# Input LayerNorm reciprocal square root on GpSimd: Newton iterations replaced by an elementwise power against a constant tile

A Trainium2 kernel in raw Bass for eight cores, reviewed for correctness before it was run.

## The reference

~~~python
import numpy as np
import jax
import jax.numpy as jnp
def _softmax(x, axis=-1):
    return jax.nn.softmax(x, axis=axis)
def _gelu(x):
    return jax.nn.gelu(x, approximate=True)
def _silu(x):
    return jax.nn.silu(x)
def _sigmoid(x):
    return jax.nn.sigmoid(x)
def _layernorm(x, axis=-1, eps=1e-5):
    m = jnp.mean(x, axis=axis, keepdims=True)
    v = jnp.var(x, axis=axis, keepdims=True)
    return (x - m) / jnp.sqrt(v + eps)
def _scatter_add(tgt, idx, src, axis=0):
    return tgt.at[idx].add(src)
def _segment_sum(src, seg, n):
    return jax.ops.segment_sum(src, seg, n)
kernel_name = 'mk_sandwich_d1_jaxref_1024_9f6f2f'
def setup_inputs(seed: int = 0):
    np.random.seed(seed)
    _w = jnp.asarray
    def _L0_attn_setup():
        import jax, jax.numpy as jnp
        import numpy as np
        GROUP = 64
        MAX_REL = 32
        def _silu(x):
            return x * jax.nn.sigmoid(x)
        def _ln(x, w, b, eps=1e-05):
            m = x.mean(-1, keepdims=True)
            v = ((x - m) ** 2).mean(-1, keepdims=True)
            return (x - m) / jnp.sqrt(v + eps) * w + b
        def _rope(x):
            n, d = (x.shape[-2], x.shape[-1])
            half = d // 2
            pos = jnp.arange(n, dtype=x.dtype)
            inv_freq = 10000.0 ** (-jnp.arange(half, dtype=x.dtype) / half)
            sinusoid = pos[:, None] * inv_freq[None, :]
            sin, cos = (jnp.sin(sinusoid), jnp.cos(sinusoid))
            x1, x2 = (x[..., :half], x[..., half:])
            return jnp.concatenate([x1 * cos - x2 * sin, x2 * cos + x1 * sin], axis=-1)
        key = jax.random.key(seed)
        ks = jax.random.split(key, 8)
        B, N, D, QK, H = (4, 4096, 1024, 256, 2048)
        s = 0.02
        return {'x': jax.random.normal(ks[0], (B, N, D), dtype=jnp.float32), 'ln1_w': jnp.ones((D,), jnp.float32), 'ln1_b': jnp.zeros((D,), jnp.float32), 'Wqk': jax.random.normal(ks[1], (QK, D), jnp.float32) * s, 'bqk': jnp.zeros((QK,), jnp.float32), 'Wv': jax.random.normal(ks[2], (H, D), jnp.float32) * s, 'bv': jnp.zeros((H,), jnp.float32), 'Wg': jax.random.normal(ks[3], (H, D), jnp.float32) * s, 'bg': jnp.zeros((H,), jnp.float32), 'Wo': jax.random.normal(ks[4], (D, H), jnp.float32) * s, 'bo': jnp.zeros((D,), jnp.float32), 'ln2_w': jnp.ones((D,), jnp.float32), 'ln2_b': jnp.zeros((D,), jnp.float32), 'gamma': jax.random.normal(ks[5], (4, QK), jnp.float32) * 0.02, 'beta': jnp.zeros((4, QK), jnp.float32), 'pos_emb': jax.random.normal(ks[6], (2 * MAX_REL + 1,), jnp.float32)}
    _L0_attn_in = _L0_attn_setup()
    def _L0_ffn_setup():
        import jax, jax.numpy as jnp
        import numpy as np
        BITS = 8
        LORA_RANK = 16
        LORA_ALPHA = 32
        SCALING = LORA_ALPHA / LORA_RANK
        def fake_quant_weight(w, bits=BITS):
            qmax = 2.0 ** (bits - 1) - 1
            scale = jnp.max(jnp.abs(w)) / qmax
            wq = jnp.clip(jnp.round(w / scale), -qmax - 1, qmax) * scale
            return w + jax.lax.stop_gradient(wq - w)
        def qat_lora_linear(x, W, b, A, B):
            Wq = fake_quant_weight(W)
            base = jnp.einsum('bsi,oi->bso', x, Wq) + b
            lora = jnp.einsum('bsr,or->bso', jnp.einsum('bsi,ri->bsr', x, A), B)
            return base + SCALING * lora
        key = jax.random.key(seed)
        ks = jax.random.split(key, 9)
        d, f = (1024, 4096)
        s_in = 1.0 / np.sqrt(d)
        s_ff = 1.0 / np.sqrt(f)
        return {'hidden_states': jax.random.normal(ks[0], (4, 2048, d), jnp.float32), 'W_fc': jax.random.normal(ks[1], (f, d), jnp.float32) * s_in, 'b_fc': jnp.zeros((f,), jnp.float32), 'A_fc': jax.random.normal(ks[2], (LORA_RANK, d), jnp.float32) * s_in, 'B_fc': jnp.zeros((f, LORA_RANK), jnp.float32), 'W_proj': jax.random.normal(ks[3], (d, f), jnp.float32) * s_ff, 'b_proj': jnp.zeros((d,), jnp.float32), 'A_proj': jax.random.normal(ks[4], (LORA_RANK, f), jnp.float32) * s_ff, 'B_proj': jnp.zeros((d, LORA_RANK), jnp.float32)}
    _L0_ffn_in = _L0_ffn_setup()
    _d = {
        "L0_attn_x": _L0_attn_in["x"],
        "L0_attn_ln1_w": _L0_attn_in["ln1_w"],
        "L0_attn_ln1_b": _L0_attn_in["ln1_b"],
        "L0_attn_Wqk": _L0_attn_in["Wqk"],
        "L0_attn_bqk": _L0_attn_in["bqk"],
        "L0_attn_Wv": _L0_attn_in["Wv"],
        "L0_attn_bv": _L0_attn_in["bv"],
        "L0_attn_Wg": _L0_attn_in["Wg"],
        "L0_attn_bg": _L0_attn_in["bg"],
        "L0_attn_Wo": _L0_attn_in["Wo"],
        "L0_attn_bo": _L0_attn_in["bo"],
        "L0_attn_ln2_w": _L0_attn_in["ln2_w"],
        "L0_attn_ln2_b": _L0_attn_in["ln2_b"],
        "L0_attn_gamma": _L0_attn_in["gamma"],
        "L0_attn_beta": _L0_attn_in["beta"],
        "L0_attn_pos_emb": _L0_attn_in["pos_emb"],
        "L0_ffn_W_fc": _L0_ffn_in["W_fc"],
        "L0_ffn_b_fc": _L0_ffn_in["b_fc"],
        "L0_ffn_A_fc": _L0_ffn_in["A_fc"],
        "L0_ffn_B_fc": _L0_ffn_in["B_fc"],
        "L0_ffn_W_proj": _L0_ffn_in["W_proj"],
        "L0_ffn_b_proj": _L0_ffn_in["b_proj"],
        "L0_ffn_A_proj": _L0_ffn_in["A_proj"],
        "L0_ffn_B_proj": _L0_ffn_in["B_proj"],
    }
    _x0 = _d["L0_attn_x"]
    _d["L0_attn_x"] = jax.random.normal(jax.random.fold_in(jax.random.key(seed), 1), (8, 2048, 1024), dtype=_x0.dtype)
    del _x0
    return _d
def reference(L0_attn_x, L0_attn_ln1_w, L0_attn_ln1_b, L0_attn_Wqk, L0_attn_bqk, L0_attn_Wv, L0_attn_bv, L0_attn_Wg, L0_attn_bg, L0_attn_Wo, L0_attn_bo, L0_attn_ln2_w, L0_attn_ln2_b, L0_attn_gamma, L0_attn_beta, L0_attn_pos_emb, L0_ffn_W_fc, L0_ffn_b_fc, L0_ffn_A_fc, L0_ffn_B_fc, L0_ffn_W_proj, L0_ffn_b_proj, L0_ffn_A_proj, L0_ffn_B_proj):
    def _L0_attn_ref(x, ln1_w, ln1_b, Wqk, bqk, Wv, bv, Wg, bg, Wo, bo, ln2_w, ln2_b, gamma, beta, pos_emb):
        import jax, jax.numpy as jnp
        import numpy as np
        GROUP = 64
        MAX_REL = 32
        def _silu(x):
            return x * jax.nn.sigmoid(x)
        def _ln(x, w, b, eps=1e-05):
            m = x.mean(-1, keepdims=True)
            v = ((x - m) ** 2).mean(-1, keepdims=True)
            return (x - m) / jnp.sqrt(v + eps) * w + b
        def _rope(x):
            n, d = (x.shape[-2], x.shape[-1])
            half = d // 2
            pos = jnp.arange(n, dtype=x.dtype)
            inv_freq = 10000.0 ** (-jnp.arange(half, dtype=x.dtype) / half)
            sinusoid = pos[:, None] * inv_freq[None, :]
            sin, cos = (jnp.sin(sinusoid), jnp.cos(sinusoid))
            x1, x2 = (x[..., :half], x[..., half:])
            return jnp.concatenate([x1 * cos - x2 * sin, x2 * cos + x1 * sin], axis=-1)
        b, n, d = x.shape
        G = GROUP
        x = _ln(x, ln1_w, ln1_b)
        qk = _silu(x @ Wqk.T + bqk)
        v = _silu(x @ Wv.T + bv)
        heads = qk[..., None, :] * gamma + beta
        quad_q, lin_q, quad_k, lin_k = (heads[..., i, :] for i in range(4))
        quad_q, lin_q, quad_k, lin_k = map(_rope, (quad_q, lin_q, quad_k, lin_k))
        g = n // G
        rs = lambda t: t.reshape(b, g, G, t.shape[-1])
        qq, lq, qkk, lk, vg = map(rs, (quad_q, lin_q, quad_k, lin_k, v))
        idx = jnp.arange(G)
        dist = jnp.clip(jnp.abs(idx[:, None] - idx[None, :]), 0, MAX_REL)
        bias = pos_emb[dist]
        quad_att = jnp.einsum('bgid,bgjd->bgij', qq, qkk) / G + bias
        attn = jax.nn.relu(quad_att) ** 2
        quad_out = jnp.einsum('bgij,bgje->bgie', attn, vg)
        lin_kv = jnp.einsum('bgnd,bgne->bde', lk, vg) / n
        lin_out = jnp.einsum('bgnd,bde->bgne', lq, lin_kv)
        qo = quad_out.reshape(b, n, -1)
        lo = lin_out.reshape(b, n, -1)
        gate = _silu(x @ Wg.T + bg)
        out = gate * (qo + lo)
        out = out @ Wo.T + bo
        return _ln(out, ln2_w, ln2_b)
    def _L0_ffn_ref(hidden_states, W_fc, b_fc, A_fc, B_fc, W_proj, b_proj, A_proj, B_proj):
        import jax, jax.numpy as jnp
        import numpy as np
        BITS = 8
        LORA_RANK = 16
        LORA_ALPHA = 32
        SCALING = LORA_ALPHA / LORA_RANK
        def fake_quant_weight(w, bits=BITS):
            qmax = 2.0 ** (bits - 1) - 1
            scale = jnp.max(jnp.abs(w)) / qmax
            wq = jnp.clip(jnp.round(w / scale), -qmax - 1, qmax) * scale
            return w + jax.lax.stop_gradient(wq - w)
        def qat_lora_linear(x, W, b, A, B):
            Wq = fake_quant_weight(W)
            base = jnp.einsum('bsi,oi->bso', x, Wq) + b
            lora = jnp.einsum('bsr,or->bso', jnp.einsum('bsi,ri->bsr', x, A), B)
            return base + SCALING * lora
        h = qat_lora_linear(hidden_states, W_fc, b_fc, A_fc, B_fc)
        h = jax.nn.gelu(h, approximate=False)
        h = qat_lora_linear(h, W_proj, b_proj, A_proj, B_proj)
        return h
    x = L0_attn_x
    x = x + _layernorm(_L0_attn_ref(_layernorm(x, axis=-1), L0_attn_ln1_w, L0_attn_ln1_b, L0_attn_Wqk, L0_attn_bqk, L0_attn_Wv, L0_attn_bv, L0_attn_Wg, L0_attn_bg, L0_attn_Wo, L0_attn_bo, L0_attn_ln2_w, L0_attn_ln2_b, L0_attn_gamma, L0_attn_beta, L0_attn_pos_emb), axis=-1)
    x = x + _layernorm(_L0_ffn_ref(_layernorm(x, axis=-1), L0_ffn_W_fc, L0_ffn_b_fc, L0_ffn_A_fc, L0_ffn_B_fc, L0_ffn_W_proj, L0_ffn_b_proj, L0_ffn_A_proj, L0_ffn_B_proj), axis=-1)
    return x
~~~

## The kernel before

This version passed the check below.

Parts that the change does not touch are left out, as marked.

~~~python
import math
import numpy as np
import concourse.bass as bass
import concourse.mybir as mybir
from concourse.bass_utils import run_bass_kernel_spmd
F32 = mybir.dt.float32
BF16 = mybir.dt.bfloat16
I32 = mybir.dt.int32
AX = mybir.AxisListType.X
AF = mybir.ActivationFunctionType
OP = mybir.AluOpType
NCORES = 8
T = 2048
D = 1024
DQK = 256
E = 2048
FF = 4096
G = 64
NT = T // 128
ND = D // 128
NF = FF // 128
EPS = 1e-5
PI = math.pi
INV2PI = 1.0 / (2.0 * PI)
PI_LO = float(np.nextafter(np.float32(np.pi), np.float32(0.0)))
LORA_SCALING = 2.0
MAGIC = float(1.5 * 2 ** 23)
RSQRT_BITS = float(0x5f3759df)
PORD = list(range(16, 20)) + list(range(24, 32)) + list(range(16)) + \
    list(range(20, 24))
HEAD_ORDER = (3, 0, 2, 1)
def proj_after(o1):
    return o1 >= 4 and o1 % 3 != 0
NP1 = sum(proj_after(o) for o in range(NF))
class Count:
    def __init__(self):
        self.n = 0
    def up(self):
        self.n += 1
        return 1
def build_nc():
    nc = bass.Bass("TRN2", target_bir_lowering=False)
    dr = lambda name, shape, dt, kind: nc.dram_tensor(name, shape, dt, kind=kind).ap()
    x_h = dr("x", [T, D], F32, "ExternalInput")
    wqk_h = dr("wqk", [128, 8 * DQK], F32, "ExternalInput")
    wv_h = dr("wv", [4, 128, 8 * 512], F32, "ExternalInput")
    wg_h = dr("wg", [4, 128, 8 * 512], F32, "ExternalInput")
    wo_h = dr("wo", [4, 128, 4 * D], F32, "ExternalInput")
    wfc_h = dr("wfc", [NF, 128, D], F32, "ExternalInput")
    wpj_h = dr("wpj", [NF, 128, D], F32, "ExternalInput")
    afc_h = dr("afc", [128, 8 * 32], F32, "ExternalInput")
    bfct_h = dr("bfct", [128, 2048], F32, "ExternalInput")
    apj_h = dr("apj", [128, NF * 32], F32, "ExternalInput")
    bpj_h = dr("bpj", [128, D], F32, "ExternalInput")
    bv_h = dr("bv", [2, 1024], F32, "ExternalInput")
    bo_h = dr("bo", [1, D], F32, "ExternalInput")
    cols_h = dr("cols", [128, 146], F32, "ExternalInput")
    ln2w_h = dr("ln2wr", [128, D], F32, "ExternalInput")
    ln2b_h = dr("ln2br", [128, D], F32, "ExternalInput")
    ident_h = dr("identb", [128, 256], BF16, "ExternalInput")
    out_h = dr("out", [T, D], F32, "ExternalOutput")
    scr_q = nc.dram_tensor("scr_q", [2, 128], F32, kind="Internal").ap()
    x2_scr = nc.dram_tensor("scr_x2", [T, D], BF16, kind="Internal").ap()
    KB = 1024
    RU = 16512
    RW = RU + 64 * KB
    RY = RW + 64 * KB
    RX = RY + 32 * KB
    RS = RX + 16 * KB
    RC = RS + 16 * KB
    def at(name, cols, dt, offset):
        return nc.alloc_sbuf_tensor_at(name, [128, cols], dt, offset=offset)
    U = at("U", 32768, BF16, RU)
    H = at("H", 32768, BF16, RU)
    TAB = at("TAB", 32768, BF16, RU)
    ZX = at("ZX", 32768, BF16, RU)
    ANG = at("ANG", 16384, F32, RU)
    TABv = TAB[:, :].rearrange("p (k s c) -> p k s c", k=4, s=16)
    ANGv = ANG[:, :].rearrange("p (k s c) -> p k s c", k=4, s=8)
    TURN = ANGv[:, :, 2, :]
    RND = ANGv[:, :, 3, :]
    M1 = TABv[:, 0:2, 15, :]
    M2 = TABv[:, 2:4, 15, :]
    def u_at(k, ei):
        return U[:, (k * 16 + ei) * 512:(k * 16 + ei + 1) * 512]
    def zx_at(t):
        i = t % 8
        o = ((i // 2) * 16 + 11 + 2 * (i % 2)) * 512
        return ZX[:, o:o + 1024]
    V = at("V", 8192, BF16, RW)
    WA = at("WA", 4096, BF16, RW + 16 * KB)
    WC = at("WC", 4096, BF16, RW + 24 * KB)
    LKT = at("LKT", 4096, BF16, RW + 32 * KB)
    WB = at("WB", 4096, BF16, RW + 40 * KB)
    LQ = at("LQ", 4096, BF16, RW + 48 * KB)
    ATT = at("ATT", 2048, BF16, RW + 56 * KB)
    LINKV = at("LINKV", 1024, BF16, RW + 60 * KB)
    WQK = at("WQK", 2048, BF16, RW + 60 * KB)
    XB = at("XB", 3 * 1024, BF16, RW)
    ZT = at("ZT", 2 * 1024, BF16, RW + 6 * KB)
    OL = at("OL", 1024, BF16, RW + 10 * KB)
    Z2 = at("Z2", 2 * 1024, BF16, RW + 12 * KB)
    WF = WB
    WPJ = at("WPJ", 32 * 1024, BF16, RW)
    WPX = at("WPX", 4 * 1024, BF16, RX)
    WOX = at("WOX", 8 * 1024, BF16, RX)
    def wpj_at(f):
        if 20 <= f < 24:
            return WPX[:, (f - 20) * 1024:(f - 19) * 1024]
        return WPJ[:, f * 1024:(f + 1) * 1024]
    def wo_at(ei):
        if ei < 8:
            return WOX[:, ei * 1024:(ei + 1) * 1024]
        w = WC if ei < 12 else WA
        return w[:, (ei % 4) * 1024:(ei % 4 + 1) * 1024]
    Y = at("Y", 16384, BF16, RY)
    OUT = at("OUT", 2 * 1024, F32, RY)
    X2T = at("X2T", 2 * 1024, BF16, RY + 8 * KB)
    def y_at(h, c, lo, n):
        o = (h * 8 + c) * 1024 + lo
        return Y[:, o:o + n]
    QK = at("QK", 2 * 1024, BF16, RX)
    UB = at("UB", 2 * 1024, BF16, RX + 4 * KB)
    LKF = at("LKF", 1024, BF16, RX + 8 * KB)
    QQ = at("QQ", 1024, BF16, RX + 10 * KB)
    QKK = at("QKK", 1024, BF16, RX + 12 * KB)
    SQ = at("SQ", 256, F32, RX + 14 * KB)
    BPJ = at("BPJ", 1024, BF16, RX + 8 * KB)
    APJ = at("APJ", 1024, BF16, RX + 10 * KB)
    BPJF = at("BPJF", 1024, F32, RX + 12 * KB)
    STG = at("STG", 4 * 1024, F32, RS)
    def stg_at(n):
        return STG[:, (n % 4) * 1024:(n % 4 + 1) * 1024]
    pos = [RC]
    def const(name, cols, dt):
        size = cols * (4 if dt == F32 else 2)
        t = at(name, cols, dt, pos[0])
        pos[0] += (size + 31) // 32 * 32
        return t
    LN2W = const("LN2W", D, BF16)
    LN2B = const("LN2B", D, BF16)
    T1 = const("T1", 1024, BF16)
    BRW = const("BRW", 1024, BF16)
    BFCT = const("BFCT", 2048, BF16)
    AFC = const("AFC", 256, BF16)
    IDON = const("IDON", 256, BF16)
    IDENT = IDON[:, 0:128]
    ONES = IDON[:, 128:256]
    COLS = const("COLS", 146, F32)
    LN1W = COLS[:, 0:8]
    LN1B = COLS[:, 8:16]
    GAMT = COLS[:, 16:24]
    BETT = COLS[:, 24:32]
    BQK = COLS[:, 32:34]
    BGC = COLS[:, 34:50]
    BFCC = COLS[:, 50:82]
    BIAS64 = COLS[:, 82:146]
    PIDX = const("PIDX", 1, F32)
    FREQ = const("FREQ", 1, F32)
    HPI = const("HPI", 1, F32)
    EPSC = const("EPSC", 1, F32)
    E16 = const("E16", 1, F32)
    NE16 = const("NE16", 1, F32)
    PSC = const("PSC", 1, F32)
    ST6 = const("ST6", 4 * 12, F32)
    MV = const("MV", 2 * 8, F32)
    VR = const("VR", 2 * 4, F32)
    RV = const("RV", 2 * 4, F32)
    LA = const("LA", 2 * 4, F32)
    LB = const("LB", 2 * 4, F32)
    NM = const("NM", 2 * 4, F32)
    RY0 = const("RY0", 2 * 4, F32)
    RT = const("RT", 2 * 4, F32)
    RYI = RY0.bitcast(I32)
    VRI = VR.bitcast(I32)
    MXP = const("MXP", 64, F32)
    MXC = const("MXC", 2, F32)
    QS = const("QS", 8, F32)
    QS2 = const("QS2", 8, F32)
    FSC = at("FSC", 2 * 128, F32, RC + 4 * KB)
    T2P = at("T2P", 1024, BF16, RC)
    PP = [nc.alloc_psum_tensor("PP%d" % i, [128, 1024], F32) for i in range(4)]
    def bank(b):
        return PP[b // 2][:, (b % 2) * 512:(b % 2 + 1) * 512]
    sm = nc.alloc_semaphore
    ld_s = sm("ld_consts")
    brw_s = sm("ld_v_bias")
    bo_s = sm("ld_out_bias")
    ln2_s = sm("ld_ln2")
    lor_s = sm("ld_lora1")
    late_s = sm("ld_lora2")
    stg_s = [sm("staged%d" % i) for i in range(4)]
    wqk_s = sm("ld_wqk")
    wv_s = [sm("ld_wv%d" % i) for i in range(4)]
    wg_s = [sm("ld_wg%d" % i) for i in range(4)]
    wo_s = sm("ld_wo")
    qsc_s = [sm("max_moved0"), sm("max_moved1")]
    xb_s = [sm("x_again%d" % i) for i in range(3)]
    st_s = [sm("x2_stored%d" % i) for i in range(3)]
    x2l_s = [sm("x2_tile0"), sm("x2_tile1")]
    ot_s = [sm("out_stored0"), sm("out_stored1")]
    idx_s = sm("iotas")
    pv = sm("pool_step")
    rs_s = sm("rsqrt_done")
    ms_s = sm("memsets")
    yTmm_s = sm("yT_mm")
    qkmm_s = sm("qk_mm")
    vmm_s = sm("v_mm")
    gmm_s = sm("gate_mm")
    lktmm_s = sm("lkT_mm")
    scmm_s = sm("score_mm")
    lkvmm_s = sm("linkv_mm")
    pamm_s = sm("att_out_mm")
    womm_s = sm("wo_tile_mm")
    y2mm_s = sm("y2T_mm")
    t1mm_s = sm("lora1_mm")
    fmm_s = sm("ffn1_mm")
    t2mm_s = sm("lora2_mm")
    f2mm_s = sm("ffn2_mm")
    freq_s = sm("freqs")
    lns_s = sm("ln_sqrt")
    ab_s = sm("ln_bias")
    yev_s = sm("yT_out")
    tab_s = sm("sincos")
    qkev_s = sm("qk_out")
    vev_s = sm("v_out")
    gev_s = sm("gate_out")
    ub_s = sm("head_affine")
    lkvev_s = sm("linkv_out")
    zev_s = sm("attn_ln_out")
    olnev_s = sm("outer_ln_out")
    z2ev_s = sm("z2_out")
    y2ev_s = sm("y2T_out")
    t1ev_s = sm("lora1_out")
    hev_s = sm("h_out")
    t2ev_s = sm("lora2_out")
    bpj_s = sm("bpj_scaled")
    ofin_s = sm("ffn_ln_out")
    dv = sm("dve_step")
    tabr_s = sm("angles")
    guess_s = sm("rsqrt_guess")
    lnv_s = sm("ln_var")
    lnb_s = sm("ln_coefs")
    zdone_s = sm("z_tile")
    rope_s = sm("rope_done")
    lkev_s = sm("lkT_out")
    att_s = sm("att_done")
    gt_s = sm("gated")
    mx_s = sm("w_tile_max")
    mxs_s = sm("w_max")
    qs_s = sm("scales")
    x2_s = sm("x2_ready")
    q1_s = sm("wfc_quant")
    q2_s = sm("wpj_quant")
    out_s = sm("out_tile")
    with nc.Block() as block:
        @block.sync
        def _(sp):
            for n in range(NT):
                if n >= 4:
                    sp.wait_ge(zdone_s, n - 3)
                sp.dma_start(out=stg_at(n), in_=x_h[n * 128:(n + 1) * 128, :]
                             ).then_inc(stg_s[n % 4], 16)
            for i in range(64):
                if i < 4:
                    sp.wait_ge(zdone_s, 13 + i)
                else:
                    sp.wait_ge(mx_s, i - 3)
                src = wfc_h[i] if i < 32 else wpj_h[i - 32]
                sp.dma_start(out=stg_at(i), in_=src
                             ).then_inc(stg_s[i % 4], 16)
            def spread_max(r):
                sp.wait_ge(mxs_s, r + 1)
                sp.dma_start(out=scr_q[r:r + 1, :].rearrange("o p -> p o"),
                             in_=MXC[:, r:r + 1]).then_inc(qsc_s[r], 16)
                sp.wait_ge(qsc_s[r], 16)
                sp.dma_start(out=FSC[:, r * 128:(r + 1) * 128],
                             in_=scr_q[r:r + 1, :].broadcast_to([128, 128])
                             ).then_inc(qsc_s[r], 16)
            spread_max(0)
            for o1 in range(4):
                sp.wait_ge(mx_s, 61 + o1)
                sp.dma_start(out=stg_at(o1), in_=wfc_h[o1]
                             ).then_inc(stg_s[o1 % 4], 16)
            spread_max(1)
            order = [("f", o1) for o1 in range(4)]
            for o1 in range(4, NF):
                order.append(("f", o1))
                if proj_after(o1):
                    order.append(("p", sum(proj_after(o) for o in range(o1))))
            order += [("p", i) for i in range(NP1, NF)]
            order += [("f", NF + o1) for o1 in range(NF)]
            for n in range(4, len(order)):
                kind, i = order[n - 4]
                sp.wait_ge(q1_s if kind == "f" else q2_s, i + 1)
                kind, i = order[n]
                src = wfc_h[i % NF] if kind == "f" else wpj_h[PORD[i]]
                sp.dma_start(out=stg_at(n), in_=src
                             ).then_inc(stg_s[n % 4], 16)
        @block.gpsimd
        def _(g):
            k_pv = Count()
            def rsqrt(k):
                o = (k % 2) * 4
                y = RY0[:, o:o + 4]
                r = RT[:, o:o + 4]
                g.wait_ge(guess_s, k + 1)
                for it in range(3):
                    if it:
                        g.wait_ge(pv, k_pv.n)
                    g.tensor_tensor(out=r, in0=y, in1=y, op=OP.mult
                                    ).then_inc(pv, k_pv.up())
                    g.wait_ge(pv, k_pv.n)
                    g.tensor_tensor(out=r, in0=r, in1=VR[:, o:o + 4],
                                    op=OP.mult).then_inc(pv, k_pv.up())
                    g.wait_ge(pv, k_pv.n)
                    g.tensor_scalar(out=r, in0=r, scalar1=-0.5, scalar2=1.5,
                                    op0=OP.mult, op1=OP.add
                                    ).then_inc(pv, k_pv.up())
                    g.wait_ge(pv, k_pv.n)
                    if it < 2:
                        g.tensor_tensor(out=y, in0=y, in1=r, op=OP.mult
                                        ).then_inc(pv, k_pv.up())
                    else:
                        g.tensor_tensor(out=RV[:, o:o + 4], in0=y, in1=r,
                                        op=OP.mult).then_inc(rs_s, 1)
            g.iota(PIDX[:, :], [[1, 1]], channel_multiplier=1,
                   allow_small_or_imprecise_dtypes=True).then_inc(idx_s, 1)
            g.dma_start(out=WQK[:, :], in_=wqk_h).then_inc(wqk_s, 16)
            g.memset(HPI[:, :], PI_LO / 2).then_inc(ms_s, 1)
            g.memset(EPSC[:, :], EPS).then_inc(ms_s, 1)
            for r in range(4):
                g.dma_start(out=BRW[32 * r:32 * r + 1, :],
                            in_=bv_h[r // 2:r // 2 + 1, :]
                            ).then_inc(brw_s, 16)
            g.iota(RND, [[512, 4], [1, 512]], channel_multiplier=0,
                   allow_small_or_imprecise_dtypes=True).then_inc(idx_s, 1)
            g.memset(ATT[:, :], 0.0).then_inc(ms_s, 1)
            g.wait_ge(stg_s[2], 16)
            g.dma_start(out=WA[:, :], in_=wv_h[0]).then_inc(wv_s[0], 16)
            rsqrt(0)
            g.wait_ge(stg_s[2], 32)
            g.dma_start(out=WB[:, :], in_=wg_h[0]).then_inc(wg_s[0], 16)
            rsqrt(1)
            rsqrt(2)
            g.dma_start(out=WC[:, :], in_=wg_h[1]).then_inc(wg_s[1], 16)
            rsqrt(3)
            g.dma_start(out=LN2W[:, :], in_=ln2w_h).then_inc(ln2_s, 16)
            g.dma_start(out=LN2B[:, :], in_=ln2b_h).then_inc(ln2_s, 16)
            g.dma_start(out=AFC[:, :], in_=afc_h).then_inc(lor_s, 16)
            g.dma_start(out=BFCT[:, :], in_=bfct_h).then_inc(lor_s, 16)
            g.wait_ge(vmm_s, 16)
            g.dma_start(out=WA[:, :], in_=wv_h[1]).then_inc(wv_s[1], 16)
            g.wait_ge(gmm_s, 16)
            g.dma_start(out=WB[:, :], in_=wg_h[2]).then_inc(wg_s[2], 16)
            g.wait_ge(att_s, 4)
            g.dma_start(out=WOX[:, 0:4096], in_=wo_h[0]).then_inc(wo_s, 16)
            g.dma_start(out=WOX[:, 4096:8192], in_=wo_h[1]).then_inc(wo_s, 16)
            g.wait_ge(gmm_s, 32)
            g.dma_start(out=WC[:, :], in_=wv_h[2]).then_inc(wv_s[2], 16)
            g.wait_ge(vmm_s, 32)
            g.dma_start(out=WA[:, :], in_=wg_h[3]).then_inc(wg_s[3], 16)
            g.dma_start(out=BRW[0:1, :], in_=bo_h).then_inc(bo_s, 16)
            g.dma_start(out=BRW[32:33, :], in_=bo_h).then_inc(bo_s, 16)
            g.wait_ge(gmm_s, 48)
            g.dma_start(out=WB[:, :], in_=wv_h[3]).then_inc(wv_s[3], 16)
            g.wait_ge(vmm_s, 48)
            g.dma_start(out=WC[:, :], in_=wo_h[2]).then_inc(wo_s, 16)
            g.wait_ge(gmm_s, 64)
            g.dma_start(out=WA[:, :], in_=wo_h[3]).then_inc(wo_s, 16)
            g.wait_ge(pamm_s, 64)
            for t in range(NT + 3):
                if t >= 3:
                    u = t - 3
                    g.wait_ge(x2_s, u + 1)
                    g.dma_start(out=x2_scr[u * 128:(u + 1) * 128, :],
                                in_=XB[:, (u % 3) * 1024:(u % 3 + 1) * 1024]
                                ).then_inc(st_s[u % 3], 16)
                    if t < NT:
                        g.wait_ge(z2ev_s, u + 1)
                        g.wait_ge(st_s[u % 3], 16 * (u // 3 + 1))
                if t < NT:
                    g.dma_start(out=XB[:, (t % 3) * 1024:(t % 3 + 1) * 1024],
                                in_=x_h[t * 128:(t + 1) * 128, :]
                                ).then_inc(xb_s[t % 3], 16)
            g.wait_ge(womm_s, NT)
            g.dma_start(out=APJ[:, :], in_=apj_h).then_inc(late_s, 16)
            g.dma_start(out=BPJF[:, :], in_=bpj_h).then_inc(late_s, 16)
            for i in range(3):
                g.wait_ge(st_s[i], 16 * len(range(i, NT, 3)))
            g.wait_ge(fmm_s, NF)
            for t in range(NT + 2):
                if t >= 2:
                    u = t - 2
                    g.wait_ge(out_s, u + 1)
                    g.dma_start(out=out_h[u * 128:(u + 1) * 128, :],
                                in_=OUT[:, (u % 2) * 1024:(u % 2 + 1) * 1024]
                                ).then_inc(ot_s[u % 2], 16)
                if t < NT:
                    g.dma_start(out=X2T[:, (t % 2) * 1024:(t % 2 + 1) * 1024],
                                in_=x2_scr[t * 128:(t + 1) * 128, :]
                                ).then_inc(x2l_s[t % 2], 16)
            g.wait_ge(ot_s[0], 16 * 8)
            g.wait_ge(ot_s[1], 16 * 8)
        @block.tensor
        def _(pe):
            def lk_transpose(r):
                pe.wait_ge(rope_s, 4 * r + 1)
                for c2 in range(2):
                    if r < 3:
                        pe.wait_ge(yev_s, 8 * r + 15 + c2)
                    elif c2 == 0:
                        pe.wait_ge(att_s, r)
                    else:
                        pe.wait_ge(lkev_s, 2 * r)
                    for tt in range(4):
                        m = pe.matmul(bank(6 + c2)[:, tt * 128:(tt + 1) * 128],
                                      LKF[:, c2 * 512 + tt * 128:
                                          c2 * 512 + (tt + 1) * 128],
                                      IDENT, start=True, stop=True)
                    m.then_inc(lktmm_s, 1)
            def scores(r):
                pe.wait_ge(rope_s, 4 * r + 3)
                pe.wait_ge(lkev_s, 2 * r + 1)
                for p in range(4):
                    for c2 in range(2):
                        m = pe.matmul(bank(6)[:, p * 128:(p + 1) * 128],
                                      QKK[:, c2 * 512 + p * 128:
                                          c2 * 512 + (p + 1) * 128],
                                      QQ[:, c2 * 512 + p * 128:
                                         c2 * 512 + (p + 1) * 128],
                                      start=c2 == 0, stop=c2 == 1)
                m.then_inc(scmm_s, 1)
            def v_chunk(gr, k):
                w = (WA, WA, WC, WB)[gr]
                if k == 0:
                    pe.wait_ge(wv_s[gr], 16)
                row = 64 * (gr // 2)
                col = (gr % 2) * 512
                for pr in range(2):
                    for q in range(2):
                        tt = 2 * pr + q
                        nv = 16 * gr + 4 * k + tt
                        if nv >= 4:
                            pe.wait_ge(vev_s, nv - 3)
                        if gr and k == 0 and tt < 2:
                            pe.wait_ge(lkvev_s, 2 * (gr - 1) + tt + 1)
                        rw = row + 32 * q
                        pe.matmul(bank(tt), ONES[rw:rw + 1, :],
                                  BRW[rw:rw + 1, col:col + 512],
                                  start=True, stop=False)
                    for q in range(2):
                        tt = 2 * pr + q
                        for c in range(ND):
                            m = pe.matmul(
                                bank(tt),
                                y_at(k // 2, c, (k % 2) * 512 + tt * 128, 128),
                                w[:, c * 512:(c + 1) * 512],
                                start=False, stop=c == ND - 1)
                        m.then_inc(vmm_s, 1)
            def gate_item(gr, k, e):
                w = (WB, WC, WB, WA)[gr]
                if k == 0 and e == 0:
                    pe.wait_ge(wg_s[gr], 16)
                ng = 16 * gr + 4 * k + e
                if gr == 0 and e < 2:
                    pe.wait_ge(qkev_s, 2 * k + e + 1)
                else:
                    pe.wait_ge(gev_s, ng - 1)
                for c in range(ND):
                    m = pe.matmul(
                        bank(4 + ng % 2),
                        w[:, c * 512 + e * 128:c * 512 + (e + 1) * 128],
                        y_at(k // 2, c, (k % 2) * 512, 512),
                        start=c == 0, stop=c == ND - 1)
                m.then_inc(gmm_s, 1)
            def gate_chunk(gr, k):
                for e in range(4):
                    gate_item(gr, k, e)
# ... lines 480 to 547 left out
            pe.wait_ge(ld_s, 32)
            pe.wait_ge(ms_s, 3)
            for c in range(ND):
                y_transpose(0, c)
            for k in range(4):
# ... lines 553 to 555 left out
                if k:
                    scores(k - 1)
                else:
                    pe.wait_ge(brw_s, 64)
                v_chunk(0, k)
# ... lines 561 to 601 left out
            def ffn1(h, o1):
                n = h * NF + o1
                ps = PP[(o1 + 1) % 3 if h == 0 else o1 % 3]
                pe.wait_ge(q1_s, n + 1)
                if o1 >= 3:
                    pe.wait_ge(hev_s, n - 2)
                elif h == 0:
                    pe.wait_ge(zev_s, 14 + o1)
                else:
                    pe.wait_ge(ofin_s, 5 + o1)
                for c in range(ND):
# ... lines 613 to 706 left out
            for i in range(3, 8):
                ps = PP[3 if i in (3, 7) else i - 4]
                if i == 7:
                    pe.wait_ge(t1ev_s, 2)
# ... lines 711 to 722 left out
            for i in range(8):
                ps = PP[(i + 2) % 3]
                if i < 3:
                    pe.wait_ge(hev_s, 62 + i)
                else:
                    pe.wait_ge(ofin_s, 8 + i - 2)
                for f in range(NF):
# ... lines 730 to 734 left out
        def _(a):
# ... lines 736 to 791 left out
            a.wait_ge(tabr_s, 1)
            a.wait_ge(ms_s, 2)
            a.activation(out=TABv[:, :, 9, :], in_=TURN, func=AF.Sin,
                         scale=2 * PI_LO).then_inc(tab_s, 1)
# ... lines 796 to 800 left out
            for k in range(4):
# ... lines 802 to 805 left out
                if k < 3:
# ... lines 807 to 816 left out
                    head(k, 3)
                else:
                    gate_out(0, k, 0, 4)
                    head(k, 2)
# ... lines 821 to 840 left out
            def ln_step(i):
                o = (i % 2) * 4
                lo = 0 if i < NT else i - NT + 1
                hi = min(i + 1, 3)
                a.wait_ge(lnv_s, i + 1)
                a.activation(out=LA[:, o + lo:o + hi], in_=RV[:, o + lo:o + hi],
                             func=AF.Sqrt).then_inc(lns_s, 1)
                a.wait_ge(lns_s, i + 1)
# ... lines 849 to 880 left out
            def h_out(h, o1):
                n = h * NF + o1
                a.wait_ge(fmm_s, n + 1)
                ps = PP[(o1 + 1) % 3 if h == 0 else o1 % 3]
                a.activation(out=H[:, o1 * 1024:(o1 + 1) * 1024],
                             in_=ps[:, :], func=AF.Gelu,
# ... lines 887 to 897 left out
            def final_out(t, ps):
                o = (t % 2) * 4
                a.wait_ge(lnv_s, 18 + t + 1)
                a.activation(out=LA[:, o + 3:o + 4], in_=RV[:, o:o + 1],
                             func=AF.Sqrt).then_inc(lns_s, 1)
                a.wait_ge(lnb_s, t + 1)
# ... lines 904 to 935 left out
            for t in range(8):
                if t == 4:
                    lora1_out(1)
                final_out(t, PP[t] if t < 4 else PP[3 if t == 7 else t - 4])
            for o1 in range(NF):
                h_out(1, o1)
# ... lines 942 to 945 left out
        def _(v):
# ... lines 947 to 962 left out
            def x_stats(k):
# ... lines 964 to 970 left out
                v.wait_ge(dv, k_dv.n)
                v.tensor_scalar(out=VR[:, o:o + 4], in0=mv3[:, :, 1],
                                scalar1=1.0 + EPS, scalar2=EPS * EPS,
                                op0=OP.mult, op1=OP.add
                                ).then_inc(dv, k_dv.up())
                v.wait_ge(dv, k_dv.n)
                v.tensor_scalar(out=RYI[:, o:o + 4], in0=VRI[:, o:o + 4],
                                scalar1=-0.5, scalar2=RSQRT_BITS, op0=OP.mult,
                                op1=OP.add).then_inc(guess_s, 1)
            def x_norm(k):
                par = k % 2
                o = par * 4
                v.wait_ge(rs_s, k + 1)
                if k >= 2:
                    v.wait_ge(yTmm_s, 8 * (k - 1))
                for tt in range(4):
                    m = MV[:, par * 8 + 2 * tt:par * 8 + 2 * tt + 1]
                    v.tensor_scalar(out=zx_at(4 * k + tt),
                                    in0=stg_at(4 * k + tt), scalar1=m,
                                    scalar2=RV[:, o + tt:o + tt + 1],
                                    op0=OP.subtract, op1=OP.mult
                                    ).then_inc(zdone_s, 1)
            def tables():
                v.wait_ge(idx_s, 2)
                v.wait_ge(freq_s, 1)
                v.tensor_scalar(out=TURN, in0=RND, scalar1=FREQ[:, 0:1],
                                scalar2=INV2PI, op0=OP.mult, op1=OP.mult
                                ).then_inc(dv, k_dv.up())
                v.wait_ge(dv, k_dv.n)
                v.tensor_scalar(out=RND, in0=TURN, scalar1=MAGIC,
                                scalar2=MAGIC, op0=OP.add, op1=OP.subtract
                                ).then_inc(dv, k_dv.up())
                v.wait_ge(dv, k_dv.n)
# ... lines 1004 to 1027 left out
            def rotate(r, j):
# ... lines 1029 to 1038 left out
                elif j == 2:
                    rope(r, 2, QKK[:, 0:512], QKK[:, 512:1024])
                else:
                    rope(r, 3, LQ[:, r * 512:(r + 1) * 512],
                         LQ[:, T + r * 512:T + (r + 1) * 512])
# ... lines 1044 to 1050 left out
            def attention(r):
# ... lines 1052 to 1054 left out
                for hf in range(2):
                    q = slice(64 * hf, 64 * hf + 64)
                    b3 = COLS[q, 82:146].unsqueeze(1).broadcast_to([64, 4, 64])
                    v.scalar_tensor_tensor(
                        out=sq3[q, :, :], in0=pc3[q, :, 64 * hf:64 * hf + 64],
                        scalar=1.0 / G, in1=b3, op0=OP.mult, op1=OP.add
                    ).then_inc(dv, k_dv.up())
                v.wait_ge(dv, k_dv.n)
                v.scalar_tensor_tensor(
                    out=at3[0:64, :, 0:64], in0=sq3[0:64, :, :], scalar=0.0,
                    in1=sq3[0:64, :, :], op0=OP.max, op1=OP.mult
                ).then_inc(dv, k_dv.up())
                v.scalar_tensor_tensor(
                    out=at3[64:128, :, 64:128], in0=sq3[64:128, :, :],
                    scalar=0.0, in1=sq3[64:128, :, :], op0=OP.max,
                    op1=OP.mult).then_inc(att_s, 1)
            def maxes(n):
                for _ in range(n):
# ... lines 1073 to 1085 left out
            def gated(gr, k):
                for e in range(4):
# ... lines 1088 to 1091 left out
                    v.tensor_tensor(out=u, in0=bank(6 + n % 2), in1=u,
                                    op=OP.mult).then_inc(gt_s, 1)
            def scales(r, qsl):
                v.wait_ge(qsc_s[r], 32)
# ... lines 1096 to 1101 left out
                v.tensor_single_scalar(out=qsl[:, 3:4], in_=qsl[:, 0:1],
                                       scalar=1.0 / 127.0, op=OP.mult
                                       ).then_inc(dv, k_dv.up())
                v.wait_ge(dv, k_dv.n)
                v.tensor_single_scalar(out=qsl[:, 2:3], in_=qsl[:, 1:2],
                                       scalar=127.0, op=OP.mult
                                       ).then_inc(dv, k_dv.up())
                v.tensor_tensor(out=qsl[:, 4:5], in0=qsl[:, 3:4],
                                in1=qsl[:, 3:4], op=OP.mult
                                ).then_inc(dv, k_dv.up())
                v.wait_ge(dv, k_dv.n)
                v.tensor_single_scalar(out=qsl[:, 5:6], in_=qsl[:, 2:3],
                                       scalar=LORA_SCALING, op=OP.mult
                                       ).then_inc(qs_s, 1)
                v.wait_ge(qs_s, r + 1)
            def quantise(qsl, dst, done_s):
                w = stage_wait()
                v.tensor_scalar(out=w, in0=w, scalar1=qsl[:, 2:3],
                                scalar2=MAGIC, op0=OP.mult, op1=OP.add
                                ).then_inc(dv, k_dv.up())
                v.wait_ge(dv, k_dv.n)
# ... lines 1123 to 1135 left out
            def ln_small(o, lo, hi, mv3):
                v.wait_ge(dv, k_dv.n)
                v.tensor_scalar(out=VR[:, o + lo:o + hi],
                                in0=mv3[:, lo:hi, 1], scalar1=1.0, scalar2=EPS,
                                op0=OP.mult, op1=OP.add
                                ).then_inc(dv, k_dv.up())
                v.tensor_single_scalar(out=NM[:, o + lo:o + hi],
                                       in_=mv3[:, lo:hi, 0], scalar=-1.0,
                                       op=OP.mult).then_inc(dv, k_dv.up())
                v.wait_ge(dv, k_dv.n)
                v.reciprocal(out=RV[:, o + lo:o + hi], in_=VR[:, o + lo:o + hi]
                             ).then_inc(lnv_s, 1)
            def ln_step(i):
# ... lines 1149 to 1168 left out
                if i >= 2:
# ... lines 1170 to 1176 left out
                    stats(xb[:, 0:512], xb[:, 512:1024], 2, mv3[:, 2, :])
                lo = 0 if i < NT else i - NT + 1
                ln_small(par * 4, lo, min(i + 1, 3), mv3)
            def final(t, ps):
# ... lines 1181 to 1185 left out
                v.scalar_tensor_tensor(
                    out=VR[:, o:o + 1], in0=mv[:, 1:2], scalar=QS2[:, 4:5],
                    in1=EPSC[:, :], op0=OP.mult, op1=OP.add
                ).then_inc(dv, k_dv.up())
                v.wait_ge(dv, k_dv.n)
                v.reciprocal(out=RV[:, o:o + 1], in_=VR[:, o:o + 1]
                             ).then_inc(lnv_s, 1)
                v.wait_ge(lns_s, 18 + t + 1)
                v.tensor_tensor(out=LA[:, o:o + 1], in0=LA[:, o + 3:o + 4],
                                in1=QS2[:, 3:4], op=OP.mult
                                ).then_inc(dv, k_dv.up())
                v.wait_ge(dv, k_dv.n)
                v.scalar_tensor_tensor(
                    out=LB[:, o:o + 1], in0=mv[:, 0:1], scalar=-1.0,
                    in1=LA[:, o:o + 1], op0=OP.mult, op1=OP.mult
                ).then_inc(lnb_s, 1)
            def final_add(t):
# ... lines 1203 to 1210 left out
            v.wait_ge(ld_s, 32)
            v.wait_ge(ms_s, 3)
            tables()
            v.tensor_single_scalar(out=E16[:, :], in_=PIDX[:, :], scalar=16.0,
                                   op=OP.is_equal).then_inc(dv, k_dv.up())
            v.wait_ge(dv, k_dv.n)
            v.tensor_scalar(out=NE16[:, :], in0=E16[:, :], scalar1=-1.0,
                            scalar2=1.0, op0=OP.mult, op1=OP.add
                            ).then_inc(dv, k_dv.up())
            for k in range(4):
# ... lines 1221 to 1246 left out
            for i in range(17):
                ln_step(i)
                if i == 1:
                    scales(1, QS2)
                    v.scalar_tensor_tensor(
                        out=PSC[:, :], in0=E16[:, :], scalar=QS2[:, 2:3],
                        in1=NE16[:, :], op0=OP.mult, op1=OP.add
                    ).then_inc(qs_s, 1)
            n_pj = 0
# ... lines 1256 to 1266 left out
            for t in range(8):
                final(t, PP[t] if t < 4 else PP[3 if t == 7 else t - 4])
                final_add(t)
            for o1 in range(4, NF):
# ... lines 1271 to 1339 left out
~~~

## The change

The first normalisation needs 1/sqrt of a folded variance for four token tiles at a time, without disturbing ScalarE's activation tables. The old code refined a bit-trick guess with three Newton steps on GpSimd, each step split into dependent instructions with semaphore waits between them. The new code fills a small tile `NHALF` with -0.5 once and computes `VR ** -0.5` straight into `RV` with one GpSimd `tensor_tensor`. This shortens the latency between the statistics and `x_norm`.

~~~diff
--- before.py
+++ after.py
@@ -158,8 +158,9 @@
     PIDX = const("PIDX", 1, F32)
     FREQ = const("FREQ", 1, F32)
     HPI = const("HPI", 1, F32)
     EPSC = const("EPSC", 1, F32)
+    NHALF = const("NHALF", 4, F32)
     E16 = const("E16", 1, F32)
     NE16 = const("NE16", 1, F32)
     PSC = const("PSC", 1, F32)
     ST6 = const("ST6", 4 * 12, F32)
@@ -304,27 +305,11 @@
                 o = (k % 2) * 4
                 y = RY0[:, o:o + 4]
                 r = RT[:, o:o + 4]
                 g.wait_ge(guess_s, k + 1)
-                for it in range(3):
-                    if it:
-                        g.wait_ge(pv, k_pv.n)
-                    g.tensor_tensor(out=r, in0=y, in1=y, op=OP.mult
-                                    ).then_inc(pv, k_pv.up())
-                    g.wait_ge(pv, k_pv.n)
-                    g.tensor_tensor(out=r, in0=r, in1=VR[:, o:o + 4],
-                                    op=OP.mult).then_inc(pv, k_pv.up())
-                    g.wait_ge(pv, k_pv.n)
-                    g.tensor_scalar(out=r, in0=r, scalar1=-0.5, scalar2=1.5,
-                                    op0=OP.mult, op1=OP.add
-                                    ).then_inc(pv, k_pv.up())
-                    g.wait_ge(pv, k_pv.n)
-                    if it < 2:
-                        g.tensor_tensor(out=y, in0=y, in1=r, op=OP.mult
-                                        ).then_inc(pv, k_pv.up())
-                    else:
-                        g.tensor_tensor(out=RV[:, o:o + 4], in0=y, in1=r,
-                                        op=OP.mult).then_inc(rs_s, 1)
+                if k == 0:
+                    g.wait_ge(ms_s, 4)
+                g.tensor_tensor(out=RV[:, o:o + 4], in0=VR[:, o:o + 4], in1=NHALF[:, :], op=OP.pow).then_inc(rs_s, 1)
             g.iota(PIDX[:, :], [[1, 1]], channel_multiplier=1,
                    allow_small_or_imprecise_dtypes=True).then_inc(idx_s, 1)
             g.dma_start(out=WQK[:, :], in_=wqk_h).then_inc(wqk_s, 16)
             g.memset(HPI[:, :], PI_LO / 2).then_inc(ms_s, 1)
@@ -335,8 +320,9 @@
                             ).then_inc(brw_s, 16)
             g.iota(RND, [[512, 4], [1, 512]], channel_multiplier=0,
                    allow_small_or_imprecise_dtypes=True).then_inc(idx_s, 1)
             g.memset(ATT[:, :], 0.0).then_inc(ms_s, 1)
+            g.memset(NHALF[:, :], -0.5).then_inc(ms_s, 1)
             g.wait_ge(stg_s[2], 16)
             g.dma_start(out=WA[:, :], in_=wv_h[0]).then_inc(wv_s[0], 16)
             rsqrt(0)
             g.wait_ge(stg_s[2], 32)
~~~

## The check

The check is the build for the chip, then a run in the instruction-level simulator with its race detector on. The run must end, and the outputs must be finite and agree with the reference within bounds. The ways it can end:

A. it passes
B. a data race: two accesses to the same memory (SBUF, PSUM or DRAM) that nothing orders, a PSUM bank conflict among them
C. a semaphore race: a wait that different increments can meet, or an increment or clear that is not ordered with a wait and can change what the wait sees
D. deadlock or hang: instructions wait on each other for ever, whether the build finds the cycle, the simulator stops, or the run times out
E. NaN or inf turns up in an output or on the way
F. wrong values: finite, but they differ from the reference by more than the check allows
G. a read of memory that was never written or still holds another tile's data, or an access out of bounds
H. the build refuses the kernel: no space, an operand or instruction that the hardware rules do not allow, or a check of the builder such as low-precision accumulation
I. the chip stops the program with an error

## The review, before the run

**Instruction legality (least trusted).** The new op is `g.tensor_tensor(out=RV[:, o:o + 4], in0=VR[:, o:o + 4], in1=NHALF[:, :], op=OP.pow)`. All three operands are fp32 SBUF tiles of shape [128, 4] with unit step, so shapes, dtypes and memory space are legal for GpSimd and no PSUM is involved. What no visible line proves is that `pow` is accepted in a two-tensor GpSimd instruction. The engine runs such ops as software loops on its cores, so a power is plausible there. Spending a whole constant tile instead of a scalar immediate suggests that this form was chosen for being accepted. A refusal at build remains the main risk.

**SBUF space.** `RC` = 16512 + 192 KiB = 213120.
- The constants up to and including `COLS` take 13920 bytes.
- The seven old one-column tiles take 224, `ST6` 192, `MV` 64, the seven small LayerNorm tiles 224, `MXP` 256, and `MXC`, `QS` and `QS2` 96.
- The old end is 213120 + 14976 = 228096. `NHALF` takes 16 bytes padded to 32, so the new end is 228128.
- The partition holds 229376 bytes, so it fits.
- The fixed overlays `FSC` (`RC + 4 * KB`) and `T2P` (`RC`) lie over `T1` and `LN2W`, which come before the insertion and do not move.

**`ms_s` counts.** The increments come from GpSimd in the order HPI, EPSC, ATT, NHALF, four in total. The old thresholds keep their meaning: `a.wait_ge(ms_s, 2)` covers HPI and EPSC, and `v.wait_ge(ms_s, 3)` and `pe.wait_ge(ms_s, 3)` cover those plus ATT. Waiting for a prefix of one engine's increments already occurred in the passing version (2 of 3). The new `g.wait_ge(ms_s, 4)` needs all four, so it covers NHALF. Its increment precedes the wait on the same queue, so it cannot block. NHALF is never rewritten, so waiting only at `k == 0` is enough.

**`VR`.** DVE writes it, waits on `dv`, then issues the guess op that increments `guess_s`. GpSimd waits `guess_s >= k + 1` before reading, so the write is ordered before the read. The half used at k is rewritten at k + 2. The read now sits in the very instruction that increments `rs_s`, so the existing `v.wait_ge(rs_s, k + 1)` in `x_norm` covers it as before.

**`RV`.** GpSimd writes once per k with `rs_s`, four increments in total, and `x_norm(k)` waits for k + 1. Reuse of the half at k + 2 is gated by `guess_s >= k + 3`, the same edge as in the old version. Later DVE writes to `RV` in the other LayerNorms are unchanged.

**`RY0`, `RT`, `pv`.** The guess op still writes `RYI`, but nothing reads it now. It remains useful as the carrier of `guess_s`. Its rewrite at k + 2 is still behind the `rs_s` handshake. `RT`, `pv` and `k_pv` are idle, and GpSimd was the only visible waiter on `pv`. Removing the Newton instructions removes their mutual dependencies as well.

**Other GpSimd work.** The weight DMA into `WB` after `rsqrt(0)` keeps its explicit wait, and `guess_s` is still waited for in each call. No destination's protection came from the deleted `pv` waits.

**Uninitialised reads.** The memset covers all [128, 4] of NHALF, and the variance op writes all four columns of the `VR` half.

**Numerics.** `VR` = var * (1 + EPS) + EPS * EPS, which is positive, so the power is finite. For unit-variance rows the result is near 1. The order is base `in0`, exponent `in1`, giving VR to the power -0.5, exactly what the three Newton steps approximated. An fp32 power is at least adequate beside the bf16 data that follows.

**Deadlock.** The cross-engine cycle is the old one: statistics, `guess_s`, `rs_s`, `x_norm`. Only the number of instructions in the middle changed.

Chances: A 0.79, B 0.02, C 0.01, D 0.01, E 0.01, F 0.03, G 0.01, H 0.11, I 0.01.

Forecast: A.

## The result

The version passed the check.

## An earlier try

An earlier version of this change failed with a data race:

~~~text
RaceCondition: Single-core race (core 0)
READ(PIDX_85) without proper synchronization with prior op WRITE(PIDX_85) which is Pool instruction #5, but this READ is only synchronized with Pool instructions through #4.
Prior Instruction I-468 :  PL Iota out=[dt.float32@PIDX_85_set:[[1, 128], [1, 1]]] pattern=[[1, 1]] channel_multiplier=1  update:S[iotas]++1
Current Instruction I-481 :  PL TensorTensor out=[dt.float32@RV_95_set:[[8, 128], [1, 4]]] in=[dt.float32@VR_94_set:[[8, 128], [1, 4]], dt.float32@PIDX_85_set:[[1, 128], [0, 4]]] op=AluOpType.pow  update:S[rsqrt_done]++1
~~~

From that version to this one:

~~~diff
--- before.py
+++ after.py
@@ -153,18 +153,19 @@
     BETT = COLS[:, 24:32]
     BQK = COLS[:, 32:34]
     BGC = COLS[:, 34:50]
     BFCC = COLS[:, 50:82]
     BIAS64 = COLS[:, 82:146]
     PIDX = const("PIDX", 1, F32)
     FREQ = const("FREQ", 1, F32)
     HPI = const("HPI", 1, F32)
     EPSC = const("EPSC", 1, F32)
+    NHALF = const("NHALF", 4, F32)
     E16 = const("E16", 1, F32)
     NE16 = const("NE16", 1, F32)
     PSC = const("PSC", 1, F32)
     ST6 = const("ST6", 4 * 12, F32)
     MV = const("MV", 2 * 8, F32)
     VR = const("VR", 2 * 4, F32)
     RV = const("RV", 2 * 4, F32)
     LA = const("LA", 2 * 4, F32)
     LB = const("LB", 2 * 4, F32)
@@ -299,31 +300,34 @@
                              ).then_inc(stg_s[n % 4], 16)
         @block.gpsimd
         def _(g):
             k_pv = Count()
             def rsqrt(k):
                 o = (k % 2) * 4
                 y = RY0[:, o:o + 4]
                 r = RT[:, o:o + 4]
                 g.wait_ge(guess_s, k + 1)
-                g.tensor_tensor(out=RV[:, o:o + 4], in0=VR[:, o:o + 4], in1=PIDX[:, :].broadcast_to([128,4]), op=OP.pow).then_inc(rs_s, 1)
+                if k == 0:
+                    g.wait_ge(ms_s, 4)
+                g.tensor_tensor(out=RV[:, o:o + 4], in0=VR[:, o:o + 4], in1=NHALF[:, :], op=OP.pow).then_inc(rs_s, 1)
             g.iota(PIDX[:, :], [[1, 1]], channel_multiplier=1,
                    allow_small_or_imprecise_dtypes=True).then_inc(idx_s, 1)
             g.dma_start(out=WQK[:, :], in_=wqk_h).then_inc(wqk_s, 16)
             g.memset(HPI[:, :], PI_LO / 2).then_inc(ms_s, 1)
             g.memset(EPSC[:, :], EPS).then_inc(ms_s, 1)
             for r in range(4):
                 g.dma_start(out=BRW[32 * r:32 * r + 1, :],
                             in_=bv_h[r // 2:r // 2 + 1, :]
                             ).then_inc(brw_s, 16)
             g.iota(RND, [[512, 4], [1, 512]], channel_multiplier=0,
                    allow_small_or_imprecise_dtypes=True).then_inc(idx_s, 1)
             g.memset(ATT[:, :], 0.0).then_inc(ms_s, 1)
+            g.memset(NHALF[:, :], -0.5).then_inc(ms_s, 1)
             g.wait_ge(stg_s[2], 16)
             g.dma_start(out=WA[:, :], in_=wv_h[0]).then_inc(wv_s[0], 16)
             rsqrt(0)
             g.wait_ge(stg_s[2], 32)
             g.dma_start(out=WB[:, :], in_=wg_h[0]).then_inc(wg_s[0], 16)
             rsqrt(1)
             rsqrt(2)
             g.dma_start(out=WC[:, :], in_=wg_h[1]).then_inc(wg_s[1], 16)
             rsqrt(3)
~~~

## Which parts matter

Each of these was run through the same check:

- the change without its part at lines 308 to 326 (from `for it in range(3):`) of the kernel before: passed the check
- the change without its part at lines 339 to 339 (from `g.wait_ge(stg_s[2], 16)`) of the kernel before: deadlocked ("DeadlockException: Deadlock detected! / simulate(): machine quiescent with 5 timeline(s) still parked — deadlock: /   core 0 I-115: parked on SemWait { wait: SyncWait { sync_type: semaphore, id: 174, ant_name: Some("z_tile"), wait_mode: sem_ge_imm, wait_value: Some(1), wait_reg: None }, receive_overhead_ns: 0 }")

## Why

The version passed, so the build took `op=OP.pow` in a GpSimd `tensor_tensor` and the outputs stayed within bounds. Two places carry the most risk.

**`NHALF`, written and read on one engine.** GpSimd writes it with `g.memset(NHALF[:, :], -0.5).then_inc(ms_s, 1)` and reads it in each `rsqrt`. Between them stands `if k == 0:` / `g.wait_ge(ms_s, 4)`.

The `ms_s` increments are HPI, EPSC, ATT and NHALF, so a value of 4 needs the last. Nothing rewrites the tile, so one wait serves all four calls.

The earlier try shows why program order was not enough for the detector. It read `PIDX`, which GpSimd's own iota had written, with no wait on `idx_s` in GpSimd's stream before that read. The detector reported a READ "only synchronized with Pool instructions through #4" against a WRITE that is "Pool instruction #5". The visible wait on `guess_s` did not cure that.

By the same reasoning, `NHALF` without its wait, or with threshold 3, would leave the memset uncovered (not run). That try would also have used the partition index as exponent, giving wrong values; the race stopped it first.

**The count of `ms_s`.** In GpSimd's code the memset comes first and the wait in `rsqrt(0)` comes later. The run without the memset has only three increments, so that wait cannot be met.
- GpSimd then never issues the `pow` that increments `rs_s`.
- DVE's `x_norm(0)` waits at `v.wait_ge(rs_s, k + 1)`, and its `zdone_s` increments come after that wait.
- SP waits at `sp.wait_ge(zdone_s, n - 3)`, which is 1 at n = 4.

The message shows one of five parked timelines waiting on `z_tile` for 1, which fits. It does not name the engine, and part of the PE code is left out.

A memset placed after `rsqrt(0)` would starve the same wait (not run). A memset placed before ATT's would let `v.wait_ge(ms_s, 3)` and `pe.wait_ge(ms_s, 3)` pass without ATT being zeroed (not run). Adding it last keeps the old thresholds true.

**The new tile alone.** The run without the `rsqrt` part keeps the Newton steps but adds the tile and the fourth increment, and it passed. So neither the 32-byte shift of the later constants nor the extra increment does harm. The end moves from 228096 to 228128, below 229376. `FSC` and `T2P` lie over constants placed before the insertion.

**`VR` and `RV`.** DVE completes the variance write, signalled by `dv`, before issuing the operation that increments `guess_s`. GpSimd waits `g.wait_ge(guess_s, k + 1)`. The single `pow` reads `VR`, writes `RV` and increments `rs_s`, so its completion covers both. Dropping the `guess_s` wait because the guess is now unused would unorder the read of `VR` (not run).

**Numbers.** `VR` is the variance times 1 + EPS, plus EPS squared, so the base is positive. Base and exponent stand in `in0` and `in1`, giving the inverse square root the Newton loop approximated.

**Not settled.** No run drops the `ms_s` wait alone. No run shows the error margin of `pow` or any change in time. The DVE calls around `x_stats` and `x_norm` are left out, so the reuse of the `VR` halves is inferred from the pass.

## On a chip

The pass leaves open how accurate and how fast a two-tensor `pow` is on the real GpSimd cores; nothing shown measures it. The Trainium skill's "GPSIMD Engine Reference" describes `tensor_tensor` as a software loop on the cores; its measured `tensor_tensor` time is for an add, and it gives none for a power.

## The review in hindsight

The forecast was right. The step that a run bears out is the `ms_s` count: four increments in order, old thresholds still covering their tiles, and "Its increment precedes the wait on the same queue, so it cannot block." The run without the memset confirms that the wait hangs on that one line.

The section could have said more about what the wait is for. It notes that `g.wait_ge(ms_s, 4)` covers NHALF, but not that the race detector asks for a wait between a GpSimd write and a GpSimd read of it; the earlier try's race is that case.

On legality, the review argued that the constant tile "suggests that this form was chosen for being accepted". That reads a purpose from the form and proves nothing. The 0.11 left on H was the honest measure of that gap, and only the build closed it.

The statement that no destination was protected by the deleted `pv` waits names no lines. The destinations loaded around the four `rsqrt` calls, such as `WB`, `WC` and `LN2W`, could have been listed.

## What to carry to other kernels

When an operand becomes a constant that the same engine writes, look for a semaphore wait between the write and the first read; program order on GpSimd did not satisfy the race detector here. When a semaphore gains a producer, list the increments in order and check that every old threshold still covers the same writes and that the new threshold can be reached before its wait. When a chain of steps collapses into one instruction, check that this instruction now carries the final increment and that the incoming wait survives even if the value it once announced is no longer used.
